# A change to a kernel

A Trainium2 kernel in Tile for eight cores. Each change is traced through the code before it is run; then its result is given, and at the end why.

## The inputs

From the reference program:

~~~python
kernel_name = 'mk_conv_seq_d1_conv_nchw256_4bc06a'
_drawn_inputs = setup_float32
def setup_float32(seed: int = 0):
    np.random.seed(seed)
    _w = jnp.asarray
    def _rec_inputs():
        import jax
        import jax.numpy as jnp
        _gk = jax.random.key(0)
        x = 7.22e-05 + 1 * jax.random.normal(jax.random.fold_in(_gk, 1), (32, 256, 32, 32), jnp.float32)
        return x
    x = _rec_inputs()
    def _L0_conv_setup():
        import jax, jax.numpy as jnp
        import numpy as np
        T_FRAME = 8
        BN_EPS = 1e-05
        def _conv1x1(x_flat, w, b):
            return jnp.einsum('oc,ncp->nop', w, x_flat) + b[None, :, None]
        key = jax.random.key(0)
        ks = jax.random.split(key, 9)
        N, C, H, W = (32, 256, 32, 32)
        scale = 1.0 / np.sqrt(C)
        return {'x': jax.random.normal(ks[0], (N, C, H, W), dtype=jnp.float32), 'w1': jax.random.normal(ks[1], (C, C), dtype=jnp.float32) * scale, 'b1': jax.random.normal(ks[2], (C,), dtype=jnp.float32) * 0.01, 'w2': jax.random.normal(ks[3], (C, C), dtype=jnp.float32) * scale, 'b2': jax.random.normal(ks[4], (C,), dtype=jnp.float32) * 0.01, 'w0': jax.random.normal(ks[5], (C, C), dtype=jnp.float32) * scale, 'b0': jax.random.normal(ks[6], (C,), dtype=jnp.float32) * 0.01, 'gamma': jax.random.normal(ks[7], (C,), dtype=jnp.float32) * 0.1 + 1.0, 'beta': jax.random.normal(ks[8], (C,), dtype=jnp.float32) * 0.01}
    _L0_conv_all = _L0_conv_setup()
    _L0_conv_in = {k: v for k, v in _L0_conv_all.items() if k in ('w1', 'b1', 'w2', 'b2', 'w0', 'b0', 'gamma', 'beta', )}
    del _L0_conv_all
    return {
        "x": x,
        "L0_conv_w1": _L0_conv_in["w1"],
        "L0_conv_b1": _L0_conv_in["b1"],
        "L0_conv_w2": _L0_conv_in["w2"],
        "L0_conv_b2": _L0_conv_in["b2"],
        "L0_conv_w0": _L0_conv_in["w0"],
        "L0_conv_b0": _L0_conv_in["b0"],
        "L0_conv_gamma": _L0_conv_in["gamma"],
        "L0_conv_beta": _L0_conv_in["beta"],
    }
def setup_float32(seed=0):
    import zlib
    import numpy as np
    out = dict(_drawn_inputs(seed))
    spreads = {}
    factors = {'L0_conv_b1': 8.0, 'L0_conv_b2': 8.0, 'L0_conv_b0': 8.0, 'L0_conv_beta': 8.0}
    for name, (base, spread) in spreads.items():
        noise = np.random.default_rng([zlib.crc32(name.encode()), seed]).standard_normal(out[name].shape)
        drawn = base * np.exp(spread * noise) if base else spread * noise
        out[name] = jnp.asarray(drawn.astype(out[name].dtype))
    for name, factor in factors.items():
        out[name] = (out[name] * factor).astype(out[name].dtype)
    return out
def setup_inputs():
    return {k: jnp.asarray(v).astype(jnp.bfloat16) for k, v in setup_float32(0).items()}
~~~

## The kernel

This version passes the check below.

~~~python
from concourse import bass, mybir
from concourse.libnrt import PhysicalAddress, logical_to_physical_core_id
from concourse.kernels.custom_comms.operand import get_peer_info
from concourse.masks import make_identity
BF = mybir.dt.bfloat16
F32 = mybir.dt.float32
ET = mybir.EngineType
ACT = mybir.ActivationFunctionType
ALU = mybir.AluOpType
P = 128
T = 8
NTOT = 32 * 1024
EPS = 1e-5
def input_shard_spec():
    return {"x": (("core_a", "core_b"), None, None, None)}
def route_to_rank0(arm):
    lg0 = arm.logical - arm.logical % 8
    p0 = PhysicalAddress.from_phys(
        logical_to_physical_core_id(lg0, arm.node_id_4, trn_type="TRN2"), node_id=arm.node_id_4)
    return get_peer_info(arm.pa, p0)
def kernel(tc, ins, outs):
    nc = tc.nc
    out = outs[0]
    x = ins["x"]
    GROUP = [list(range(8))]
    pid = nc.sync.partition_id()
    h = pid % 2
    xv = x.rearrange("f (c p) y z -> f p c (y z)", p=P)
    import contextlib
    es = contextlib.ExitStack()
    with es:
        keep = es.enter_context(tc.sbuf_pool(name="keep", bufs=1))
        ps = es.enter_context(tc.psum_pool(name="ps", bufs=1))
        w1 = keep.tile([P, 2, 256], BF, name="w1")
        w2 = keep.tile([P, 2, 256], BF, name="w2")
        w0 = keep.tile([P, 2, 256], BF, name="w0")
        xin = keep.tile([P, 2, T, 1024], BF, name="xin")
        vecs = keep.tile([6, P], BF, name="vecs")
        for w, nm in ((w1, "L0_conv_w1"), (w2, "L0_conv_w2")):
            nc.scalar.dma_start(out=w[:], in_=ins[nm].rearrange("(o p) c -> p o c", p=P))
        def load_x(f):
            nc.sync.dma_start(out=xin[:, :, f, 0:512], in_=xv[f][:, :, bass.ds(h * 512, 512)])
            nc.sync.dma_start(out=xin[:, :, f, 512:1024], in_=xv[f][:, :, bass.ds(512 - h * 512, 512)])
        load_x(0)
        nc.scalar.dma_start(out=w0[:], in_=ins["L0_conv_w0"].rearrange("(o p) c -> p o c", p=P))
        for i, nm in enumerate(("L0_conv_b1", "L0_conv_gamma", "L0_conv_beta")):
            nc.scalar.dma_start(out=vecs[2 * i:2 * i + 2, :], in_=ins[nm].rearrange("(o p) -> o p", p=P))
        ident = keep.tile([P, P], BF, name="ident")
        make_identity(nc, ident[:])
        ones = keep.tile([P, 1], F32, name="ones")
        nc.gpsimd.memset(ones[:], 1.0)
        UT = keep.tile([P, T, 4, 272], BF, name="UT")
        nc.gpsimd.memset(UT[:, :, :, 256:257], 1.0)
        Rall = keep.tile([P, T * 4], F32, name="Rall")
        p1 = tc.sbuf_pool(name="p1", bufs=1)
        p1e = p1.__enter__()
        pe = tc.sbuf_pool(name="pE", bufs=3)
        pE = pe.__enter__()
        xT = p1e.tile([P, T, 8, 272], BF, name="xT")
        nc.gpsimd.memset(xT[:, :, :, 256:257], 1.0)
        def tr_x(f):
            for c in range(2):
                nc.sync.dma_start_transpose(out=xT[:, f, :, c * P:(c + 1) * P], in_=xin[:, c, f, :])
        load_x(1)
        tr_x(0)
        for f in range(2, T):
            load_x(f)
            tr_x(f - 1)
        tr_x(T - 1)
        m_sb = keep.tile([P, 2, 256], BF, name="m_sb")
        r_sb = keep.tile([P, 2], F32, name="r_sb")
        w0T = keep.tile([P, 2, 256], BF, name="w0T")
        w0T32 = keep.tile([P, 2, 256], F32, name="w0T32")
        w0T2 = keep.tile([P, 256], F32, name="w0T2")
        vcol = keep.tile([P, 6], F32, name="vcol")
        b1c = keep.tile([P, 2], BF, name="b1c")
        def S_tile(name):
            return ps.tile([P, 2, 512], F32, name=name, tag="S", bufs=2)
        def u_tile(name, dt=F32, n=512):
            return ps.tile([P, n], dt, name=name, tag="u", bufs=2)
        def q_tile(name, dt=F32, n=512):
            return ps.tile([P, n], dt, name=name, tag="q", bufs=1)
        mp = S_tile("mp")
        for mh in range(2):
            for oh in range(2):
                nc.tensor.matmul(mp[:, mh, 0:256], lhsT=w1[:, oh, mh * P:(mh + 1) * P], rhs=w2[:, oh, :],
                                 start=oh == 0, stop=oh == 1)
        nc.vector.tensor_copy(m_sb[:], mp[:, :, 0:256])
        vp = q_tile("vp", BF, 1024)
        nc.tensor.transpose(vp[:, 0:6], vecs[:], ident[0:6, 0:6])
        nc.vector.tensor_copy(vcol[:], vp[:, 0:6])
        nc.vector.tensor_copy(b1c[:], vcol[:, 0:2])
        rp = q_tile("rp")
        for mh in range(2):
            for oh in range(2):
                nc.tensor.matmul(rp[:, mh:mh + 1], lhsT=w2[:, oh, mh * P:(mh + 1) * P], rhs=b1c[:, oh:oh + 1],
                                 start=oh == 0, stop=oh == 1)
        nc.vector.tensor_copy(r_sb[:], rp[:, 0:2])
        wp = u_tile("wp", BF, 1024)
        for c in range(2):
            for o in range(2):
                nc.tensor.transpose(wp[:, c * 256 + o * P:c * 256 + (o + 1) * P], w0[:, o, c * P:(c + 1) * P], ident[:])
        nc.vector.tensor_copy(w0T[:], wp[:, 0:512].rearrange("p (c o) -> p c o", c=2))
        nc.gpsimd.tensor_copy(w0T32[:], w0T[:])
        nc.gpsimd.tensor_scalar(w0T2[:], w0T32[:, 0, :], 2.0, None, ALU.mult)
        cov = ps.tile([P, 512], F32, name="cov", tag="cov", bufs=1)
        attn = [(0, 0)] + [(t - 1, t - 2) for t in range(2, T)]
        a_of = [0, 0] + list(range(1, 7))
        qs, Es = {}, {}
        def do_q(i):
            f1 = attn[i][0]
            q = pE.tile([P, 2, 512], BF, name=f"q{i}", tag="q")
            for half in range(2):
                qp = q_tile(f"qp{i}_{half}")
                for kh in range(2):
                    nc.tensor.matmul(qp[:], lhsT=m_sb[:, kh, half * P:(half + 1) * P], rhs=xin[:, kh, f1, 0:512],
                                     start=kh == 0, stop=kh == 1)
                nc.vector.tensor_scalar(q[:, half, :], qp[:], r_sb[:, half:half + 1], None, ALU.add)
            qs[i] = q
            Es[i] = pE.tile([P, 8, 512], BF, name=f"E{i}", tag="E")
        def do_S(i, jj):
            f2 = attn[i][1]
            sp = S_tile(f"sp{i}_{jj}")
            for k in range(2):
                j = 2 * jj + k
                for kh in range(2):
                    nc.tensor.matmul(sp[:, k, :], lhsT=xin[:, kh, f2, j * P:(j + 1) * P], rhs=qs[i][:, kh, :],
                                     start=kh == 0, stop=kh == 1)
            nc.scalar.activation(Es[i][:, 2 * jj:2 * jj + 2, :], sp[:], ACT.Exp, scale=1.0 / 16)
        def do_U(f, tb):
            E = Es[a_of[f]]
            up = u_tile(f"up{f}_{tb}")
            for j in range(8):
                nc.tensor.matmul(up[:, 0:257], lhsT=E[:, j, tb * P:(tb + 1) * P], rhs=xT[:, f, j, 0:257],
                                 start=j == 0, stop=j == 7)
            i = f * 4 + tb
            nc.vector.reciprocal(Rall[:, i:i + 1], up[:, 256:257])
            nc.vector.tensor_scalar(UT[:, f, tb, 0:256], up[:, 0:256], Rall[:, i:i + 1], None, ALU.mult)
        def do_cov(f, tb):
            first, last = (f, tb) == (0, 0), (f, tb) == (T - 1, 3)
            nc.tensor.matmul(cov[:, 0:257], lhsT=UT[:, f, tb, 0:P], rhs=UT[:, f, tb, 0:257], start=first, stop=last,
                             skip_group_check=True)
            nc.tensor.matmul(cov[:, 257:386], lhsT=UT[:, f, tb, P:256], rhs=UT[:, f, tb, P:257], start=first, stop=last,
                             skip_group_check=True)
        do_q(0)
        for jj in range(4):
            do_S(0, jj)
        pend = []
        for f in range(T):
            nxt = {0: 1}.get(f, f) if f != 1 else None
            if nxt is not None and nxt < 7:
                do_q(nxt)
            else:
                nxt = None
            for tb in range(4):
                if nxt is not None:
                    do_S(nxt, tb)
                do_U(f, tb)
                pend.append((f, tb))
                if len(pend) > 1:
                    do_cov(*pend.pop(0))
        while pend:
            do_cov(*pend.pop(0))
        pe.__exit__(None, None, None)
        p1.__exit__(None, None, None)
        tail = es.enter_context(tc.sbuf_pool(name="tail", bufs=1))
        recv = [tail.tile([P, T, 2, 512], BF, name=f"recv{r}") for r in range(1, 8)]
        gath = tail.tile([8, 516], F32, name="gath")
        pkt = keep.tile([1, 516], F32, name="pkt")
        covs = keep.tile([P, 386], F32, name="covs")
        U = keep.tile([P, T, 2, 512], BF, name="U")
        zout = U
        nc.vector.tensor_copy(covs[:, 0:193], cov[:, 0:193])
        nc.scalar.copy(covs[:, 193:386], cov[:, 193:386])
        pp = S_tile("pp")
        nc.tensor.matmul(pp[:, 0, 0:256], lhsT=covs[:, 0:128], rhs=w0T32[:, 0, :], start=True, stop=True)
        nc.tensor.matmul(pp[:, 1, 0:256], lhsT=covs[:, 257:385], rhs=w0T32[:, 1, :], start=True, stop=False)
        nc.tensor.matmul(pp[:, 1, 0:256], lhsT=covs[:, 128:256], rhs=w0T2[:], start=False, stop=True)
        prod = keep.tile([P, 2, 256], F32, name="prod")
        nc.vector.tensor_tensor(prod[:], pp[:, :, 0:256], w0T32[:], ALU.mult)
        rowp = q_tile("rowp")
        for c in range(2):
            nc.tensor.matmul(rowp[0:1, 256:512], lhsT=covs[:, (256, 385)[c]:(257, 386)[c]], rhs=w0T32[:, c, :],
                             start=c == 0, stop=c == 1)
        for c in range(2):
            nc.tensor.matmul(rowp[0:1, 0:256], lhsT=ones[:], rhs=prod[:, c, :], start=c == 0, stop=c == 1)
        nc.vector.memset(pkt[:, 512:516], 0.0)
        nc.vector.tensor_copy(pkt[:, 0:512], rowp[0:1, :])
        def do_tr(f):
            tp = u_tile(f"tp{f}", BF, 1024)
            for c in range(2):
                for tb in range(4):
                    nc.tensor.transpose(tp[:, c * 512 + tb * P:c * 512 + (tb + 1) * P], UT[:, f, tb, c * P:(c + 1) * P], ident[:])
            eng = nc.vector.tensor_copy if f % 2 == 0 else nc.scalar.copy
            eng(U[:, f].rearrange("p c t -> p (c t)"), tp[:])
        def do_Z(f):
            zp = S_tile(f"zp{f}")
            for o in range(2):
                for c in range(2):
                    nc.tensor.matmul(zp[:, o, :], lhsT=w0T[:, c, o * P:(o + 1) * P], rhs=U[:, f, c, :],
                                     start=c == 0, stop=c == 1)
            return zp
        ov = out.rearrange("(v t) (h p) y x -> v t p h (y x)", v=4, h=2)
        with tc.collective(replica_groups=GROUP, shared_outs=[gath[:]] + [r[:] for r in recv], sems=9) as cc:
            inc = cc.remote_dma_broadcast_einops(gath[:], pkt[:], remote_sem=cc.sems[8], repeat="R p f -> S (R p) f")
            cc.wait_inc(cc.sems[8], inc, acquire=[gath[:]])
            for f in range(T):
                do_tr(f)
            st = q_tile("st")
            for k in range(4):
                nc.tensor.matmul(st[:, k:k + 1], lhsT=gath[:, k * P:(k + 1) * P], rhs=ones[0:8, :], start=True, stop=True)
            sm = keep.tile([P, 16], F32, name="sm")
            nc.vector.tensor_scalar(sm[:, 0:4], st[:, 0:4], 1.0 / NTOT, None, ALU.mult)
            nc.vector.tensor_tensor(sm[:, 4:6], sm[:, 2:4], sm[:, 2:4], ALU.mult)
            nc.vector.tensor_tensor(sm[:, 6:8], sm[:, 0:2], sm[:, 4:6], ALU.subtract)
            nc.vector.tensor_scalar(sm[:, 6:8], sm[:, 6:8], 0.0, EPS, ALU.max, ALU.add)
            nc.scalar.activation(sm[:, 8:10], sm[:, 6:8], ACT.Sqrt)
            nc.vector.reciprocal(sm[:, 8:10], sm[:, 8:10])
            nc.vector.tensor_tensor(sm[:, 10:12], sm[:, 8:10], vcol[:, 2:4], ALU.mult)
            nc.vector.tensor_tensor(sm[:, 12:14], sm[:, 10:12], sm[:, 2:4], ALU.mult)
            nc.vector.tensor_tensor(sm[:, 12:14], vcol[:, 4:6], sm[:, 12:14], ALU.subtract)
            with tc.sbuf_pool(name="zt", bufs=3) as zpool:
                for f in range(T):
                    zp = do_Z(f)
                    zt = zpool.tile([P, 2, 512], BF, name=f"zt{f}", tag="zt")
                    for o in range(2):
                        nc.scalar.activation(zt[:, o, :], zp[:, o, :], ACT.Identity, bias=sm[:, 12 + o:13 + o],
                                             scale=sm[:, 10 + o:11 + o])
                    nc.vector.tensor_tensor(zout[:, f], zt[:], xin[:, :, f, 0:512], ALU.add)
                for arm in tc.SwitchCoreId([ET.Pool, ET.SP], n=256):
                    r = arm.logical % 8
                    if r == 0:
                        cc.wait_entry_barrier(synchronizes=[])
                        for k in range(T):
                            nc.sync.dma_start(out=ov[0, k][:, :, 0:512], in_=zout[:, k])
                        for k in range(T):
                            cc.wait_inc(cc.sems[k], 16 * 3 + 8 * 4, acquire=[y[:, k] for y in recv])
                            for s in range(1, 8):
                                nc.sync.dma_start(out=ov[s // 2, k][:, :, (s % 2) * 512:(s % 2) * 512 + 512], in_=recv[s - 1][:, k])
                    else:
                        i = route_to_rank0(arm)
                        for k in range(T):
                            cc.remote_dma(recv[r - 1][:, k], zout[:, k], remote_sem=cc.sems[k], pid=i.peer_pid,
                                          routing_id=i.peer_routing_id, dma_engine_mask=i.peer_dma_mask)
~~~

## The check

Each version is built for the chip and then run in the instruction-level simulator with its race detector on. The run must end, and the outputs must be finite and agree with the reference within bounds. A version can fail by a data race, a semaphore race, a deadlock, NaN or inf, wrong values, a read of memory that it has not written, or a refusal by the build. The simulator fills memory that was never written with NaN and refuses most reads of bytes that still belong to an earlier tile. Tile gives a tile its slot at its first write; tiles of one tag take their slots in the order in which the code first writes them, while other ready work may be reordered; a deadlock over slots is found when the kernel is built. The race detector takes semaphore waits and drains, with what follows from them, as order. Queue order serves between TensorE's matmuls and transposes, except in the row-tile case below; on another engine it does not order a compute instruction's write after an earlier compute instruction's read, whatever the distance. It also counts as data races, when nothing orders them, two engines on one PSUM bank and 32-partition quadrant, reads included; two matmuls from different row tiles of one tiling mode into one bank and quadrant; and two Pool instructions in which different Q7 cores both read or both write the same 16 partitions, the cores being counted from each operand's start partition. A wait on an engine's compute instruction covers its earlier compute instructions. Most reads of SBUF or PSUM bytes last written under another tensor's name are refused, padding included.

## Change 1, to the kernel above

~~~diff
--- before.py
+++ after.py
@@ -1,16 +1,21 @@
+import contextlib
 from concourse import bass, mybir
 from concourse.libnrt import PhysicalAddress, logical_to_physical_core_id
 from concourse.kernels.custom_comms.operand import get_peer_info
 from concourse.masks import make_identity
 BF = mybir.dt.bfloat16
 F32 = mybir.dt.float32
+F32R = mybir.dt.float32r
 ET = mybir.EngineType
 ACT = mybir.ActivationFunctionType
 ALU = mybir.AluOpType
+AX = mybir.AxisListType
 P = 128
 T = 8
 NTOT = 32 * 1024
 EPS = 1e-5
+GROUP = [list(range(8))]
+N_DMA_TR = 6
 def input_shard_spec():
     return {"x": (("core_a", "core_b"), None, None, None)}
 def route_to_rank0(arm):
@@ -20,225 +25,275 @@
     return get_peer_info(arm.pa, p0)
 def kernel(tc, ins, outs):
     nc = tc.nc
+    with contextlib.ExitStack() as es:
+        es.enter_context(tc.manual_schedule(engines={ET.PE, ET.Activation, ET.DVE}))
+        body(tc, nc, ins, outs, es)
+def body(tc, nc, ins, outs, es):
     out = outs[0]
     x = ins["x"]
-    GROUP = [list(range(8))]
     pid = nc.sync.partition_id()
     h = pid % 2
     xv = x.rearrange("f (c p) y z -> f p c (y z)", p=P)
-    import contextlib
-    es = contextlib.ExitStack()
-    with es:
-        keep = es.enter_context(tc.sbuf_pool(name="keep", bufs=1))
-        ps = es.enter_context(tc.psum_pool(name="ps", bufs=1))
-        w1 = keep.tile([P, 2, 256], BF, name="w1")
-        w2 = keep.tile([P, 2, 256], BF, name="w2")
-        w0 = keep.tile([P, 2, 256], BF, name="w0")
-        xin = keep.tile([P, 2, T, 1024], BF, name="xin")
-        vecs = keep.tile([6, P], BF, name="vecs")
-        for w, nm in ((w1, "L0_conv_w1"), (w2, "L0_conv_w2")):
-            nc.scalar.dma_start(out=w[:], in_=ins[nm].rearrange("(o p) c -> p o c", p=P))
-        def load_x(f):
-            nc.sync.dma_start(out=xin[:, :, f, 0:512], in_=xv[f][:, :, bass.ds(h * 512, 512)])
-            nc.sync.dma_start(out=xin[:, :, f, 512:1024], in_=xv[f][:, :, bass.ds(512 - h * 512, 512)])
-        load_x(0)
-        nc.scalar.dma_start(out=w0[:], in_=ins["L0_conv_w0"].rearrange("(o p) c -> p o c", p=P))
-        for i, nm in enumerate(("L0_conv_b1", "L0_conv_gamma", "L0_conv_beta")):
-            nc.scalar.dma_start(out=vecs[2 * i:2 * i + 2, :], in_=ins[nm].rearrange("(o p) -> o p", p=P))
-        ident = keep.tile([P, P], BF, name="ident")
-        make_identity(nc, ident[:])
-        ones = keep.tile([P, 1], F32, name="ones")
-        nc.gpsimd.memset(ones[:], 1.0)
-        UT = keep.tile([P, T, 4, 272], BF, name="UT")
-        nc.gpsimd.memset(UT[:, :, :, 256:257], 1.0)
-        Rall = keep.tile([P, T * 4], F32, name="Rall")
-        p1 = tc.sbuf_pool(name="p1", bufs=1)
-        p1e = p1.__enter__()
-        pe = tc.sbuf_pool(name="pE", bufs=3)
-        pE = pe.__enter__()
-        xT = p1e.tile([P, T, 8, 272], BF, name="xT")
-        nc.gpsimd.memset(xT[:, :, :, 256:257], 1.0)
-        def tr_x(f):
+    keep = es.enter_context(tc.sbuf_pool(name="keep", bufs=1))
+    ps = es.enter_context(tc.psum_pool(name="ps", bufs=1))
+    def S_tile(name):
+        return ps.tile([P, 2, 512], F32, name=name, tag="S", bufs=2)
+    def u_tile(name, dt=F32, n=512):
+        return ps.tile([P, n], dt, name=name, tag="u", bufs=2)
+    def q_tile(name, dt=F32, n=512):
+        return ps.tile([P, n], dt, name=name, tag="q", bufs=1)
+    w1 = keep.tile([P, 2, 256], BF, name="w1")
+    w2 = keep.tile([P, 2, 256], BF, name="w2")
+    w0 = keep.tile([P, 2, 256], BF, name="w0")
+    xin = keep.tile([P, 2, T, 1024], BF, name="xin")
+    vecs = keep.tile([6, P], BF, name="vecs")
+    def load_x(f):
+        nc.sync.dma_start(out=xin[:, :, f, 0:512], in_=xv[f][:, :, bass.ds(h * 512, 512)])
+        nc.sync.dma_start(out=xin[:, :, f, 512:1024], in_=xv[f][:, :, bass.ds(512 - h * 512, 512)])
+    def row(nm):
+        return ins[nm].rearrange("(o p) -> o p", p=P)
+    nc.scalar.dma_start(out=w1[:], in_=ins["L0_conv_w1"].rearrange("(o p) c -> p o c", p=P))
+    nc.gpsimd.dma_start(out=w2[:], in_=ins["L0_conv_w2"].rearrange("(o p) c -> p o c", p=P))
+    load_x(0)
+    nc.scalar.dma_start(out=vecs[0:2, :], in_=row("L0_conv_b1"))
+    nc.scalar.dma_start(out=vecs[2:4, :], in_=row("L0_conv_gamma"))
+    nc.scalar.dma_start(out=vecs[4:6, :], in_=row("L0_conv_beta"))
+    nc.scalar.dma_start(out=w0[:], in_=ins["L0_conv_w0"].rearrange("(o p) c -> p o c", p=P))
+    junk = keep.tile([P, 512], BF, name="junk")
+    nc.vector.memset(junk[:], 0.0)
+    warm = u_tile("warm")
+    for i in range(9):
+        nc.tensor.matmul(warm[:], lhsT=junk[:, 0:P], rhs=junk[:], start=True, stop=True)
+    ident = keep.tile([P, P], BF, name="ident")
+    make_identity(nc, ident[:])
+    ones = keep.tile([P, 1], F32, name="ones")
+    nc.gpsimd.memset(ones[:], 1.0)
+    onec = keep.tile([P, 2, 4], F32R, name="onec")
+    us4 = keep.tile([P, 2, 2, 4], F32R, name="us4")
+    nc.gpsimd.memset(onec[:], 0.0)
+    nc.gpsimd.memset(us4[:], 0.0)
+    for o in range(2):
+        nc.gpsimd.memset(onec[:, o, o:o + 1], 1.0)
+    sel = keep.tile([32, 4], F32, name="sel")
+    UT = keep.tile([P, T, 4, 272], BF, name="UT")
+    nc.gpsimd.memset(UT[:, :, :, 256:257], 1.0)
+    Rall = keep.tile([P, T * 4], F32, name="Rall")
+    U = keep.tile([P, T, 2, 512], BF, name="U")
+    zout = U
+    p1 = tc.sbuf_pool(name="p1", bufs=1)
+    p1e = p1.__enter__()
+    pe = tc.sbuf_pool(name="pE", bufs=3)
+    pE = pe.__enter__()
+    xT = p1e.tile([P, T, 8, 272], BF, name="xT")
+    nc.gpsimd.memset(xT[:, :, :, 256:257], 1.0)
+    def tr_x(f):
+        for c in range(2):
+            nc.sync.dma_start_transpose(out=xT[:, f, :, c * P:(c + 1) * P], in_=xin[:, c, f, :])
+    load_x(1)
+    tr_x(0)
+    for f in range(2, T):
+        load_x(f)
+        tr_x(f - 1)
+    tr_x(T - 1)
+    m_sb = keep.tile([P, 2, 256], BF, name="m_sb")
+    r_sb = keep.tile([P, 2], F32, name="r_sb")
+    w0T = keep.tile([P, 2, 256], BF, name="w0T")
+    w0R = keep.tile([P, 3, 256], F32R, name="w0R")
+    vcol = keep.tile([P, 6], F32, name="vcol")
+    b1c = keep.tile([P, 2], BF, name="b1c")
+    attn = [(0, 0)] + [(t - 1, t - 2) for t in range(2, T)]
+    a_of = [0, 0] + list(range(1, 7))
+    qs, Es = {}, {}
+    def q_mm(i):
+        f1 = attn[i][0]
+        qs[i] = pE.tile([P, 2, 512], BF, name=f"q{i}", tag="q")
+        Es[i] = pE.tile([P, 8, 512], BF, name=f"E{i}", tag="E")
+        for half in range(2):
+            qp = q_tile(f"qp{i}_{half}")
+            for kh in range(2):
+                nc.tensor.matmul(qp[:], lhsT=m_sb[:, kh, half * P:(half + 1) * P], rhs=xin[:, kh, f1, 0:512],
+                                 start=kh == 0, stop=kh == 1)
+            nc.vector.tensor_scalar(qs[i][:, half, :], qp[:], r_sb[:, half:half + 1], None, ALU.add)
+    def do_S(i, jj):
+        f2 = attn[i][1]
+        sp = S_tile(f"sp{i}_{jj}")
+        for k in range(2):
+            j = 2 * jj + k
+            for kh in range(2):
+                nc.tensor.matmul(sp[:, k, :], lhsT=xin[:, kh, f2, j * P:(j + 1) * P], rhs=qs[i][:, kh, :],
+                                 start=kh == 0, stop=kh == 1)
+        nc.scalar.activation(Es[i][:, 2 * jj:2 * jj + 2, :], sp[:], ACT.Exp, scale=1.0 / 16)
+    def do_U(f, tb):
+        E = Es[a_of[f]]
+        up = u_tile(f"up{f}_{tb}")
+        for j in range(8):
+            nc.tensor.matmul(up[:, 0:257], lhsT=E[:, j, tb * P:(tb + 1) * P], rhs=xT[:, f, j, 0:257],
+                             start=j == 0, stop=j == 7)
+        i = f * 4 + tb
+        nc.vector.reciprocal(Rall[:, i:i + 1], up[:, 256:257])
+        nc.vector.tensor_scalar(UT[:, f, tb, 0:256], up[:, 0:256], Rall[:, i:i + 1], None, ALU.mult)
+    cov = ps.tile([P, 512], F32, name="cov", tag="cov", bufs=1)
+    def do_cov(f, tb):
+        first, last = (f, tb) == (0, 0), (f, tb) == (T - 1, 3)
+        nc.tensor.matmul(cov[:, 0:257], lhsT=UT[:, f, tb, 0:P], rhs=UT[:, f, tb, 0:257], start=first, stop=last,
+                         skip_group_check=True)
+        nc.tensor.matmul(cov[:, 257:386], lhsT=UT[:, f, tb, P:256], rhs=UT[:, f, tb, P:257], start=False, stop=last,
+                         skip_group_check=True)
+    mp = S_tile("mp")
+    for mh in range(2):
+        for oh in range(2):
+            nc.tensor.matmul(mp[:, mh, 0:256], lhsT=w1[:, oh, mh * P:(mh + 1) * P], rhs=w2[:, oh, :],
+                             start=oh == 0, stop=oh == 1)
+    nc.vector.tensor_copy(m_sb[:, 0, :], mp[:, 0, 0:256])
+    nc.scalar.copy(m_sb[:, 1, :], mp[:, 1, 0:256])
+    vp = u_tile("vp", BF, 1024)
+    nc.tensor.transpose(vp[:, 0:6], vecs[:], ident[0:6, 0:6])
+    nc.vector.tensor_copy(b1c[:], vp[:, 0:2])
+    nc.vector.tensor_copy(vcol[:], vp[:, 0:6])
+    rp = u_tile("rp")
+    for mh in range(2):
+        for oh in range(2):
+            nc.tensor.matmul(rp[:, mh:mh + 1], lhsT=w2[:, oh, mh * P:(mh + 1) * P], rhs=b1c[:, oh:oh + 1],
+                             start=oh == 0, stop=oh == 1)
+    nc.vector.tensor_copy(r_sb[:], rp[:, 0:2])
+    q_mm(0)
+    do_S(0, 0)
+    do_S(0, 1)
+    wp = u_tile("wp", BF, 1024)
+    for c in range(2):
+        for o in range(2):
+            nc.tensor.transpose(wp[:, c * 256 + o * P:c * 256 + (o + 1) * P], w0[:, o, c * P:(c + 1) * P], ident[:])
+    nc.vector.tensor_copy(w0T[:], wp[:, 0:512].rearrange("p (c o) -> p c o", c=2))
+    nc.vector.tensor_copy(w0R[:, 0:2, :], w0T[:])
+    nc.vector.tensor_scalar(w0R[:, 2, :], w0T[:, 0, :], 2.0, None, ALU.mult)
+    nc.vector.tensor_reduce(sel[:], ident[0:32, 0:32].rearrange("p (r k) -> p k r", k=4), AX.X, ALU.add)
+    nc.vector.tensor_scalar(sel[:], sel[:], 1.0 / NTOT, None, ALU.mult)
+    do_S(0, 2)
+    do_S(0, 3)
+    q_mm(1)
+    s_frame = {0: 1, 2: 2, 3: 3, 4: 4, 5: 5, 6: 6}
+    pend = []
+    for f in range(T):
+        i = s_frame.get(f)
+        for tb in range(4):
+            if i is not None:
+                do_S(i, tb)
+            do_U(f, tb)
+            pend.append((f, tb))
+            if len(pend) > 1:
+                do_cov(*pend.pop(0))
+            if tb == 2 and f + 1 in s_frame and s_frame[f + 1] > 1:
+                q_mm(s_frame[f + 1])
+        if f < N_DMA_TR:
             for c in range(2):
-                nc.sync.dma_start_transpose(out=xT[:, f, :, c * P:(c + 1) * P], in_=xin[:, c, f, :])
-        load_x(1)
-        tr_x(0)
-        for f in range(2, T):
-            load_x(f)
-            tr_x(f - 1)
-        tr_x(T - 1)
-        m_sb = keep.tile([P, 2, 256], BF, name="m_sb")
-        r_sb = keep.tile([P, 2], F32, name="r_sb")
-        w0T = keep.tile([P, 2, 256], BF, name="w0T")
-        w0T32 = keep.tile([P, 2, 256], F32, name="w0T32")
-        w0T2 = keep.tile([P, 256], F32, name="w0T2")
-        vcol = keep.tile([P, 6], F32, name="vcol")
-        b1c = keep.tile([P, 2], BF, name="b1c")
-        def S_tile(name):
-            return ps.tile([P, 2, 512], F32, name=name, tag="S", bufs=2)
-        def u_tile(name, dt=F32, n=512):
-            return ps.tile([P, n], dt, name=name, tag="u", bufs=2)
-        def q_tile(name, dt=F32, n=512):
-            return ps.tile([P, n], dt, name=name, tag="q", bufs=1)
-        mp = S_tile("mp")
-        for mh in range(2):
-            for oh in range(2):
-                nc.tensor.matmul(mp[:, mh, 0:256], lhsT=w1[:, oh, mh * P:(mh + 1) * P], rhs=w2[:, oh, :],
-                                 start=oh == 0, stop=oh == 1)
-        nc.vector.tensor_copy(m_sb[:], mp[:, :, 0:256])
-        vp = q_tile("vp", BF, 1024)
-        nc.tensor.transpose(vp[:, 0:6], vecs[:], ident[0:6, 0:6])
-        nc.vector.tensor_copy(vcol[:], vp[:, 0:6])
-        nc.vector.tensor_copy(b1c[:], vcol[:, 0:2])
-        rp = q_tile("rp")
-        for mh in range(2):
-            for oh in range(2):
-                nc.tensor.matmul(rp[:, mh:mh + 1], lhsT=w2[:, oh, mh * P:(mh + 1) * P], rhs=b1c[:, oh:oh + 1],
-                                 start=oh == 0, stop=oh == 1)
-        nc.vector.tensor_copy(r_sb[:], rp[:, 0:2])
-        wp = u_tile("wp", BF, 1024)
+                nc.sync.dma_start_transpose(out=U[:, f, c].rearrange("p (b t) -> p b t", b=4),
+                                            in_=UT[:, f, :, c * P:(c + 1) * P])
+    pe.__exit__(None, None, None)
+    p1.__exit__(None, None, None)
+    tail = es.enter_context(tc.sbuf_pool(name="tail", bufs=1))
+    recv = [tail.tile([P, T, 2, 512], BF, name=f"recv{r}") for r in range(1, 8)]
+    gath = tail.tile([32, P], F32, name="gath")
+    zpool = es.enter_context(tc.sbuf_pool(name="zt", bufs=3))
+    pkt = keep.tile([4, P], F32, name="pkt")
+    covs = keep.tile([P, 386], F32R, name="covs")
+    prod = keep.tile([P, 2, 256], F32R, name="prod")
+    scr = keep.tile([P, 2], F32, name="scr")
+    def tr_mm(f):
+        tp = u_tile(f"tp{f}", BF, 1024)
+        for c in range(2):
+            for tb in range(4):
+                nc.tensor.transpose(tp[:, c * 512 + tb * P:c * 512 + (tb + 1) * P],
+                                    UT[:, f, tb, c * P:(c + 1) * P], ident[:])
+        return tp
+    def do_Z(f):
+        zp = S_tile(f"zp{f}")
+        for o in range(2):
+            for c in range(2):
+                nc.tensor.matmul(zp[:, o, :], lhsT=w0T[:, c, o * P:(o + 1) * P], rhs=U[:, f, c, :],
+                                 start=c == 0, stop=c == 1)
+        return zp
+    trs = list(range(N_DMA_TR, T))
+    tp_a = tr_mm(trs[0])
+    do_cov(*pend.pop(0))
+    assert not pend
+    nc.vector.tensor_copy(covs[:, 0:257], cov[:, 0:257])
+    nc.scalar.copy(covs[:, 257:386], cov[:, 257:386])
+    nc.scalar.copy(us4[:, 0, :, 2], cov[:, 256:386:129])
+    nc.scalar.copy(us4[:, 1, :, 3], cov[:, 256:386:129])
+    nc.scalar.activation(scr[:, 0:1], ones[:], ACT.Sqrt)
+    pp = S_tile("pp")
+    nc.tensor.matmul(pp[:, 0, 0:256], lhsT=covs[:, 0:128], rhs=w0R[:, 0, :], start=True, stop=True)
+    nc.tensor.matmul(pp[:, 1, 0:256], lhsT=covs[:, 257:385], rhs=w0R[:, 1, :], start=True, stop=False)
+    nc.tensor.matmul(pp[:, 1, 0:256], lhsT=covs[:, 128:256], rhs=w0R[:, 2, :], start=False, stop=True)
+    nc.vector.tensor_tensor(prod[:, 0, :], pp[:, 0, 0:256], w0R[:, 0, :], ALU.mult)
+    nc.vector.tensor_tensor(prod[:, 1, :], pp[:, 1, 0:256], w0R[:, 1, :], ALU.mult)
+    tp_b = tr_mm(trs[1])
+    rowp = q_tile("rowp")
+    n = 0
+    for kind in range(2):
         for c in range(2):
             for o in range(2):
-                nc.tensor.transpose(wp[:, c * 256 + o * P:c * 256 + (o + 1) * P], w0[:, o, c * P:(c + 1) * P], ident[:])
-        nc.vector.tensor_copy(w0T[:], wp[:, 0:512].rearrange("p (c o) -> p c o", c=2))
-        nc.gpsimd.tensor_copy(w0T32[:], w0T[:])
-        nc.gpsimd.tensor_scalar(w0T2[:], w0T32[:, 0, :], 2.0, None, ALU.mult)
-        cov = ps.tile([P, 512], F32, name="cov", tag="cov", bufs=1)
-        attn = [(0, 0)] + [(t - 1, t - 2) for t in range(2, T)]
-        a_of = [0, 0] + list(range(1, 7))
-        qs, Es = {}, {}
-        def do_q(i):
-            f1 = attn[i][0]
-            q = pE.tile([P, 2, 512], BF, name=f"q{i}", tag="q")
-            for half in range(2):
-                qp = q_tile(f"qp{i}_{half}")
-                for kh in range(2):
-                    nc.tensor.matmul(qp[:], lhsT=m_sb[:, kh, half * P:(half + 1) * P], rhs=xin[:, kh, f1, 0:512],
-                                     start=kh == 0, stop=kh == 1)
-                nc.vector.tensor_scalar(q[:, half, :], qp[:], r_sb[:, half:half + 1], None, ALU.add)
-            qs[i] = q
-            Es[i] = pE.tile([P, 8, 512], BF, name=f"E{i}", tag="E")
-        def do_S(i, jj):
-            f2 = attn[i][1]
-            sp = S_tile(f"sp{i}_{jj}")
-            for k in range(2):
-                j = 2 * jj + k
-                for kh in range(2):
-                    nc.tensor.matmul(sp[:, k, :], lhsT=xin[:, kh, f2, j * P:(j + 1) * P], rhs=qs[i][:, kh, :],
-                                     start=kh == 0, stop=kh == 1)
-            nc.scalar.activation(Es[i][:, 2 * jj:2 * jj + 2, :], sp[:], ACT.Exp, scale=1.0 / 16)
-        def do_U(f, tb):
-            E = Es[a_of[f]]
-            up = u_tile(f"up{f}_{tb}")
-            for j in range(8):
-                nc.tensor.matmul(up[:, 0:257], lhsT=E[:, j, tb * P:(tb + 1) * P], rhs=xT[:, f, j, 0:257],
-                                 start=j == 0, stop=j == 7)
-            i = f * 4 + tb
-            nc.vector.reciprocal(Rall[:, i:i + 1], up[:, 256:257])
-            nc.vector.tensor_scalar(UT[:, f, tb, 0:256], up[:, 0:256], Rall[:, i:i + 1], None, ALU.mult)
-        def do_cov(f, tb):
-            first, last = (f, tb) == (0, 0), (f, tb) == (T - 1, 3)
-            nc.tensor.matmul(cov[:, 0:257], lhsT=UT[:, f, tb, 0:P], rhs=UT[:, f, tb, 0:257], start=first, stop=last,
-                             skip_group_check=True)
-            nc.tensor.matmul(cov[:, 257:386], lhsT=UT[:, f, tb, P:256], rhs=UT[:, f, tb, P:257], start=first, stop=last,
-                             skip_group_check=True)
-        do_q(0)
-        for jj in range(4):
-            do_S(0, jj)
-        pend = []
+                if kind == 0:
+                    l, r = us4[:, o, c, :], w0R[:, c, o * P:(o + 1) * P]
+                else:
+                    l, r = onec[:, o, :], prod[:, c, o * P:(o + 1) * P]
+                nc.tensor.matmul(rowp[0:4, 0:P], lhsT=l, rhs=r, start=n == 0, stop=n == 7)
+                n += 1
+    nc.vector.tensor_copy(pkt[:], rowp[0:4, 0:P])
+    nc.scalar.copy(U[:, trs[0]].rearrange("p c t -> p (c t)"), tp_a[:])
+    nc.vector.tensor_copy(U[:, trs[1]].rearrange("p c t -> p (c t)"), tp_b[:])
+    ov = out.rearrange("(v t) (h p) y x -> v t p h (y x)", v=4, h=2)
+    with tc.collective(replica_groups=GROUP, shared_outs=[gath[:]] + [r[:] for r in recv], sems=T + 2) as cc:
+        inc = cc.remote_dma_broadcast_einops(gath[:], pkt[:], remote_sem=cc.sems[T + 1], repeat="R p f -> S (R p) f")
+        cc.wait_inc(cc.sems[T + 1], inc, acquire=[gath[:]])
+        zps = {0: do_Z(0), 1: do_Z(1)}
+        st = q_tile("st")
+        nc.tensor.matmul(st[:, 0:4], lhsT=gath[:], rhs=sel[:], start=True, stop=True)
+        sm = keep.tile([P, 16], F32, name="sm")
+        ex2, mean, msq, var, sd, a, b = (sm[:, 2 * i:2 * i + 2] for i in range(7))
+        nc.scalar.activation(msq, st[:, 2:4], ACT.Square)
+        nc.vector.tensor_copy(sm[:, 0:4], st[:, 0:4])
+        nc.vector.tensor_tensor(var, ex2, msq, ALU.subtract)
+        nc.vector.tensor_scalar(var, var, 0.0, EPS, ALU.max, ALU.add)
+        nc.scalar.activation(sd, var, ACT.Sqrt)
+        nc.vector.reciprocal(sd, sd)
+        nc.vector.tensor_tensor(a, sd, vcol[:, 2:4], ALU.mult)
+        nc.vector.scalar_tensor_tensor(b, a, -1.0, mean, ALU.mult, ALU.mult)
+        nc.vector.tensor_tensor(b, b, vcol[:, 4:6], ALU.add)
         for f in range(T):
-            nxt = {0: 1}.get(f, f) if f != 1 else None
-            if nxt is not None and nxt < 7:
-                do_q(nxt)
+            zp = zps.pop(f)
+            zt = zpool.tile([P, 2, 512], BF, name=f"zt{f}", tag="zt")
+            for o in range(2):
+                if o == 1 and f % 2 == 0:
+                    nc.vector.tensor_scalar(zt[:, o, :], zp[:, o, :], a[:, o:o + 1], b[:, o:o + 1], ALU.mult, ALU.add)
+                else:
+                    nc.scalar.activation(zt[:, o, :], zp[:, o, :], ACT.Identity, bias=b[:, o:o + 1], scale=a[:, o:o + 1])
+            nc.vector.tensor_tensor(zout[:, f], zt[:], xin[:, :, f, 0:512], ALU.add)
+            if f + 2 < T:
+                zps[f + 2] = do_Z(f + 2)
+        def sem_of(r, k):
+            return cc.sems[0 if r < 4 else T] if k == 0 else cc.sems[k]
+        for arm in tc.SwitchCoreId([ET.Pool, ET.SP], n=256):
+            r = arm.logical % 8
+            if r == 0:
+                cc.wait_entry_barrier(synchronizes=[])
+                def store(s, k):
+                    src = zout if s == 0 else recv[s - 1]
+                    nc.sync.dma_start(out=ov[s // 2, k][:, :, (s % 2) * 512:(s % 2) * 512 + 512], in_=src[:, k])
+                store(0, 0)
+                cc.wait_inc(sem_of(1, 0), 16 * 3, acquire=[y[:, 0] for y in recv[0:3]])
+                for s in range(1, 4):
+                    store(s, 0)
+                store(0, 1)
+                cc.wait_inc(sem_of(4, 0), 8 * 4, acquire=[y[:, 0] for y in recv[3:]])
+                for s in range(4, 8):
+                    store(s, 0)
+                for k in range(1, T):
+                    cc.wait_inc(cc.sems[k], 16 * 3 + 8 * 4, acquire=[y[:, k] for y in recv])
+                    for s in range(0 if k > 1 else 1, 8):
+                        store(s, k)
             else:
-                nxt = None
-            for tb in range(4):
-                if nxt is not None:
-                    do_S(nxt, tb)
-                do_U(f, tb)
-                pend.append((f, tb))
-                if len(pend) > 1:
-                    do_cov(*pend.pop(0))
-        while pend:
-            do_cov(*pend.pop(0))
-        pe.__exit__(None, None, None)
-        p1.__exit__(None, None, None)
-        tail = es.enter_context(tc.sbuf_pool(name="tail", bufs=1))
-        recv = [tail.tile([P, T, 2, 512], BF, name=f"recv{r}") for r in range(1, 8)]
-        gath = tail.tile([8, 516], F32, name="gath")
-        pkt = keep.tile([1, 516], F32, name="pkt")
-        covs = keep.tile([P, 386], F32, name="covs")
-        U = keep.tile([P, T, 2, 512], BF, name="U")
-        zout = U
-        nc.vector.tensor_copy(covs[:, 0:193], cov[:, 0:193])
-        nc.scalar.copy(covs[:, 193:386], cov[:, 193:386])
-        pp = S_tile("pp")
-        nc.tensor.matmul(pp[:, 0, 0:256], lhsT=covs[:, 0:128], rhs=w0T32[:, 0, :], start=True, stop=True)
-        nc.tensor.matmul(pp[:, 1, 0:256], lhsT=covs[:, 257:385], rhs=w0T32[:, 1, :], start=True, stop=False)
-        nc.tensor.matmul(pp[:, 1, 0:256], lhsT=covs[:, 128:256], rhs=w0T2[:], start=False, stop=True)
-        prod = keep.tile([P, 2, 256], F32, name="prod")
-        nc.vector.tensor_tensor(prod[:], pp[:, :, 0:256], w0T32[:], ALU.mult)
-        rowp = q_tile("rowp")
-        for c in range(2):
-            nc.tensor.matmul(rowp[0:1, 256:512], lhsT=covs[:, (256, 385)[c]:(257, 386)[c]], rhs=w0T32[:, c, :],
-                             start=c == 0, stop=c == 1)
-        for c in range(2):
-            nc.tensor.matmul(rowp[0:1, 0:256], lhsT=ones[:], rhs=prod[:, c, :], start=c == 0, stop=c == 1)
-        nc.vector.memset(pkt[:, 512:516], 0.0)
-        nc.vector.tensor_copy(pkt[:, 0:512], rowp[0:1, :])
-        def do_tr(f):
-            tp = u_tile(f"tp{f}", BF, 1024)
-            for c in range(2):
-                for tb in range(4):
-                    nc.tensor.transpose(tp[:, c * 512 + tb * P:c * 512 + (tb + 1) * P], UT[:, f, tb, c * P:(c + 1) * P], ident[:])
-            eng = nc.vector.tensor_copy if f % 2 == 0 else nc.scalar.copy
-            eng(U[:, f].rearrange("p c t -> p (c t)"), tp[:])
-        def do_Z(f):
-            zp = S_tile(f"zp{f}")
-            for o in range(2):
-                for c in range(2):
-                    nc.tensor.matmul(zp[:, o, :], lhsT=w0T[:, c, o * P:(o + 1) * P], rhs=U[:, f, c, :],
-                                     start=c == 0, stop=c == 1)
-            return zp
-        ov = out.rearrange("(v t) (h p) y x -> v t p h (y x)", v=4, h=2)
-        with tc.collective(replica_groups=GROUP, shared_outs=[gath[:]] + [r[:] for r in recv], sems=9) as cc:
-            inc = cc.remote_dma_broadcast_einops(gath[:], pkt[:], remote_sem=cc.sems[8], repeat="R p f -> S (R p) f")
-            cc.wait_inc(cc.sems[8], inc, acquire=[gath[:]])
-            for f in range(T):
-                do_tr(f)
-            st = q_tile("st")
-            for k in range(4):
-                nc.tensor.matmul(st[:, k:k + 1], lhsT=gath[:, k * P:(k + 1) * P], rhs=ones[0:8, :], start=True, stop=True)
-            sm = keep.tile([P, 16], F32, name="sm")
-            nc.vector.tensor_scalar(sm[:, 0:4], st[:, 0:4], 1.0 / NTOT, None, ALU.mult)
-            nc.vector.tensor_tensor(sm[:, 4:6], sm[:, 2:4], sm[:, 2:4], ALU.mult)
-            nc.vector.tensor_tensor(sm[:, 6:8], sm[:, 0:2], sm[:, 4:6], ALU.subtract)
-            nc.vector.tensor_scalar(sm[:, 6:8], sm[:, 6:8], 0.0, EPS, ALU.max, ALU.add)
-            nc.scalar.activation(sm[:, 8:10], sm[:, 6:8], ACT.Sqrt)
-            nc.vector.reciprocal(sm[:, 8:10], sm[:, 8:10])
-            nc.vector.tensor_tensor(sm[:, 10:12], sm[:, 8:10], vcol[:, 2:4], ALU.mult)
-            nc.vector.tensor_tensor(sm[:, 12:14], sm[:, 10:12], sm[:, 2:4], ALU.mult)
-            nc.vector.tensor_tensor(sm[:, 12:14], vcol[:, 4:6], sm[:, 12:14], ALU.subtract)
-            with tc.sbuf_pool(name="zt", bufs=3) as zpool:
-                for f in range(T):
-                    zp = do_Z(f)
-                    zt = zpool.tile([P, 2, 512], BF, name=f"zt{f}", tag="zt")
-                    for o in range(2):
-                        nc.scalar.activation(zt[:, o, :], zp[:, o, :], ACT.Identity, bias=sm[:, 12 + o:13 + o],
-                                             scale=sm[:, 10 + o:11 + o])
-                    nc.vector.tensor_tensor(zout[:, f], zt[:], xin[:, :, f, 0:512], ALU.add)
-                for arm in tc.SwitchCoreId([ET.Pool, ET.SP], n=256):
-                    r = arm.logical % 8
-                    if r == 0:
-                        cc.wait_entry_barrier(synchronizes=[])
-                        for k in range(T):
-                            nc.sync.dma_start(out=ov[0, k][:, :, 0:512], in_=zout[:, k])
-                        for k in range(T):
-                            cc.wait_inc(cc.sems[k], 16 * 3 + 8 * 4, acquire=[y[:, k] for y in recv])
-                            for s in range(1, 8):
-                                nc.sync.dma_start(out=ov[s // 2, k][:, :, (s % 2) * 512:(s % 2) * 512 + 512], in_=recv[s - 1][:, k])
-                    else:
-                        i = route_to_rank0(arm)
-                        for k in range(T):
-                            cc.remote_dma(recv[r - 1][:, k], zout[:, k], remote_sem=cc.sems[k], pid=i.peer_pid,
-                                          routing_id=i.peer_routing_id, dma_engine_mask=i.peer_dma_mask)
+                i = route_to_rank0(arm)
+                for k in range(T):
+                    cc.remote_dma(recv[r - 1][:, k], zout[:, k], remote_sem=sem_of(r, k), pid=i.peer_pid,
+                                  routing_id=i.peer_routing_id, dma_engine_mask=i.peer_dma_mask)
~~~

### Trace

1. The diff, in order.
- Imports, `F32R`, `AX`, `GROUP`, `N_DMA_TR = 6`; the body runs under `tc.manual_schedule` for PE, Activation and DVE.
- `w2` loads from the Pool queue; `junk`, and `warm` (tag u) with nine matmuls.
- `onec`, `us4` (F32R) and `sel` [32,4]; `U`, already in `keep`, moves up.
- `w0T32`, `w0T2` become `w0R` [P,3,256] F32R; `vp`, `rp` move to tag u.
- `do_q` becomes `q_mm`, hoisted to `tb == 2` of the previous frame.
- The second cov matmul takes `start=False`.
- U for frames 0..5 comes from DMA transposes, for 6 and 7 from PE.
- The packet is [4,128] and `gath` [32,128]; the statistics are rewritten.
- `sems=T + 2`; frame 0 uses two semaphores; zt is shared by ACT and DVE.

2. PSUM. S is 2×2 banks, u 2, q 1, cov 1: 8 banks, unchanged. With three engines held in written order, could a slot wait form a cycle? Tag u is written as warm, vp, rp, wp, up0_0 and on. Rp takes warm's slot, which has no reader; wp takes vp's, whose two DVE copies precede. At the end up7_2, up7_3, tp_a, tp_b: tp_a needs the DVE reads of up7_2, tp_b those of up7_3, all issued earlier. Both are live until the U copies, and no third u tile follows. Closed.

3. Tag q, one slot: qp0_0 is read by the DVE add before qp0_1 is written, and each add is printed straight after its matmuls. Then rowp, read by `nc.vector.tensor_copy(pkt[:], rowp[0:4, 0:P])`, then st. Tag S: pp, zp0, zp1, and zp2 is issued after the zt instructions of frame 0. PE needs nothing that DVE or ACT issue later.

4. E and q, three slots. E0 serves f = 0 and 1; E1 is written by `do_S(1, tb)` at f=0 and read at f=2. `q_mm(2)` comes at f=1, tb=2; E2 is written at f=2 and read at f=3. E3 reuses E0's slot, first written at f=3, after U(1,3). E6 is written at f=6 and read at f=7 (`a_of[7]` = 6). At f=1 `s_frame.get(1)` is None, so no S runs. Every E is filled before its reader on PE.

5. Cov bits. `start=first` on columns 0:257 clears the whole bank's written bits and sets its own columns. Does the second matmul at (0,0), with `start=False`, add to stale data? Its columns 257:386 have bits clear, so it overwrites, as the Trainium skill (PSUM) states for a matmul without the first flag. At (0,1) both add, and at (7,3) both add. This no longer clears the first group's bits. After the loop `pend` holds only (7,3); it is popped once and the assertion holds.

6. DMA transpose into U. Input `UT[:, f, :, c*P:(c+1)*P]` is [128,4,128], output [128,4,128]. With the relation the xT lines use, out[q,b,p] = in[p, b, q], so U[q,f,c,b*128+p] = UT[p,f,b,c*128+q]. The PE path puts the transpose of UT block tb at `c * 512 + tb * P`: the same layout. Block stride is 544 bytes, 17×32, and the dtype is 2-byte into SBUF from SP, as the Trainium skill (DMA) requires. All transposes issue from SP, so there is a single transposing stream. Columns 256 to 271 are not read. The 3-D input is the one form not used before; no printed rule rejects it.

7. Statistics. `us4[:, 0, :, 2]` takes cov columns 256 and 385 (256:386:129), two values per partition, matching [P,2]. With kind 0, l = us4[:, o, c, :] fills only row 2+o, adding w0·u over c. With kind 1, `onec[:, o, :]` has 1.0 in column o, filling row o with column sums of prod. Eight matmuls form one group, start at n=0, stop at n=7, in rowp[0:4,0:128]. The zero columns come from the memsets over the full `onec` and `us4`, so no unwritten byte is read.

8. pp[:,0] uses cov00; pp[:,1] uses cov11 (257:385) plus cov01 transposed times 2·w0T0 (`w0R[:, 2, :]`): the same quadratic form as before. Both operands are F32R in each matmul, and the writers (DVE, ACT, Pool) write F32R tiles.

9. `gath` row is 4r+k. `sel[p,k]` sums ident[p,4r+k] over r: one where p%4 = k, then scaled by 1/NTOT. st[:,0:2] is E[z²], st[:,2:4] the mean. msq is its square, var their difference, clamped at 0 plus EPS. sd goes through Sqrt and reciprocal; a = sd·gamma; b = −a·mean + beta. sm columns 0 to 13 are each written before being read.

10. Two engines on one PSUM bank: st is read by ACT (Square) and DVE (copy); cov by DVE and ACT. Is the pair ordered? Each pair lies within one tile, and Tile orders any two engines' accesses to one bank of a tensor. For zp, o=0 and o=1 are different banks, and likewise mp[:,0] and mp[:,1]. Closed.

11. WAR on U: DVE writes `zout[:, f]` after zt[f], which needs zp[f], which needs PE's reads of U[f]. Closed by data flow. The zt pool has 3 buffers and each is read by the following add.

12. Semaphores: indices 0..7, 8 = sems[T], 9 = sems[T+1]; T + 2 = 10 covers them. For k=0, ranks 1..3 raise sems[0], waited at 48; ranks 4..7 raise sems[8], waited at 32. The sum is the earlier 16*3+8*4. Does each of ranks 1..3 give 16 and each of 4..7 give 8? The printed lines do not show how `get_peer_info` sets `peer_dma_mask`; three of one kind and four of the other fits ranks 1..3 against 4..7. For k ≥ 1 the wait is the old total. Stores (0,0), (0,1), then s from 1 for k=1 and from 0 for k>1: each slice once.

13. Space. Keep is about 80.5 KB, recv 114688 B, gath 512, zt 6144: about 202 KB against about 212,800 B, some 10 KB spare. During attention, keep plus 34816 plus 30720 is lower.

14. Weighing: slot order, written bits, layouts and bank sharing close. What stays open is builder legality of F32R memsets and of the 3-D transpose input, and the split of increments by rank. The riskiest new access is the frame 0 read of recv after a wait on part of the senders; each wait acquires only the buffers of the ranks that raise its semaphore, and the 48 and 32 close it if those ranks give 16 and 8 each. The forecast is a pass.

Verdict before the run: it passes the check (chance of passing: 75 in 100).

### Result

The version was refused by the build.

~~~text
AssertionError: memset: ap has dtype dt.float32r, which MEMSET cannot write (the compiler back end fails NEFF generation with NCC_IXCG864, an ISA check); memset a float32 bitcast of the access pattern instead, ap.bitcast(dt.float32), which fills it with the constant's float32 bits (a float32r matmul truncates the low 12 mantissa bits of whatever the tile holds)
~~~

## Trying a fix

The message says that a MEMSET was given an access pattern of dtype float32r, which it cannot write. Change 1 declares `onec` and `us4` as F32R and then fills them with `nc.gpsimd.memset(onec[:], 0.0)`, `nc.gpsimd.memset(us4[:], 0.0)` and, twice, `nc.gpsimd.memset(onec[:, o, o:o + 1], 1.0)`. The first is reached first, and the other two lines have the same slip. Step 14 left the legality open without settling it. The tiles must stay F32R, since they stand against `w0R` and `prod` in the statistics matmuls, and their zeros must still be written. The repair has to write the same bytes through a float32 view. The remaining memsets write BF or F32 tiles (`junk`, `ones`, `UT`, `xT`) and need nothing.

~~~diff
--- before.py
+++ after.py
@@ -71,8 +71,8 @@
     onec = keep.tile([P, 2, 4], F32R, name="onec")
     us4 = keep.tile([P, 2, 2, 4], F32R, name="us4")
-    nc.gpsimd.memset(onec[:], 0.0)
-    nc.gpsimd.memset(us4[:], 0.0)
+    nc.gpsimd.memset(onec[:].bitcast(F32), 0.0)
+    nc.gpsimd.memset(us4[:].bitcast(F32), 0.0)
     for o in range(2):
-        nc.gpsimd.memset(onec[:, o, o:o + 1], 1.0)
+        nc.gpsimd.memset(onec[:, o, o:o + 1].bitcast(F32), 1.0)
     sel = keep.tile([32, 4], F32, name="sel")
     UT = keep.tile([P, T, 4, 272], BF, name="UT")
~~~

All three lines now memset as float32, the form that the message names, over the same bytes of the same tiles, so space and order do not change. Both 0.0 and 1.0 have zero low mantissa bits, so the float32r truncation leaves them exact. The refusal came early in the build and may have hidden another one: the three-dimensional transpose input, the small float32r matmuls, or a slot order. A pass is the likelier outcome. Chance of passing: 72 in 100.

The patched version was refused by the build.

~~~text
AssertionError: Input must optimize to a 2D shape: [[8704, 128], [272, 4], [1, 128]]
~~~

### A second try, on top of the first

The memset refusal is gone, and a refusal that it hid now shows. The message wants a transpose input that collapses to two dims. Its pattern is 128 partitions at step 8704, then 4 blocks at step 272, then 128 elements: `UT[:, f, :, c * P:(c + 1) * P]`, with 8704 = 8·4·272. The padded row of 272 exceeds the 128 elements taken, so the last two dims cannot merge. Change 1 brought this in, and step 6 left the form open. The `xT` transposes read contiguous rows of `xin` and put blocks in a three-dim output. A repair needs a contiguous run on the input side. Within one `tb`, both halves are adjacent, `UT[:, f, tb, 0:256]`, and its two blocks belong at `U[:, f, :, tb * P:(tb + 1) * P]`. Repacking UT instead would disturb the cov operand of 257 columns.

~~~diff
--- before.py
+++ after.py
@@ -186,7 +186,6 @@
                 q_mm(s_frame[f + 1])
         if f < N_DMA_TR:
-            for c in range(2):
-                nc.sync.dma_start_transpose(out=U[:, f, c].rearrange("p (b t) -> p b t", b=4),
-                                            in_=UT[:, f, :, c * P:(c + 1) * P])
+            for tb in range(4):
+                nc.sync.dma_start_transpose(out=U[:, f, :, tb * P:(tb + 1) * P], in_=UT[:, f, tb, 0:256])
     pe.__exit__(None, None, None)
     p1.__exit__(None, None, None)
~~~

The input is now 128 rows of 256 adjacent elements, and output[q, c, p] takes UT[p, f, tb, c·128 + q], the layout that the PE path writes. Four transposes per frame cover all 1024 columns once, 24 in all instead of 12, all from SP. Starts at multiples of 544 and 256 bytes stay multiples of 32. Space is unchanged. The small float32r matmuls and the split of increments by rank remain untried, so another fault may still show. Chance of passing: 70 in 100.

The patched version passed the check.

The run confirms both repairs together: the check passes, though the patched version was not run on a chip. The patch cures both faults for the check: the memsets write the same bytes through a float32 view, and each transpose reads one contiguous run. Every part of the change stays; the six frames use 24 transposes where the change wrote 12. No run tested the transpose hunk alone.

## Why change 1 failed

Two rules of the builder decide the case, and both come from its messages. MEMSET cannot write an access pattern of dtype float32r; a float32 bitcast of the same bytes is legal. The input of a DMA transpose must collapse to two dimensions. Neither is about slots, waits or values.

The old kernel had no float32r tile: `ones`, `covs`, `prod` and `w0T32` were F32, so its memsets met no such rule. The bytes of 0.0 and 1.0 have zero low 12 mantissa bits, so truncation in a float32r matmul loses nothing.

The old kernel also transposed with the DMA only from `xin[:, c, f, :]`, one contiguous run of 1024 elements per partition, and brought UT into U on PE. In UT a half of each of its four blocks is 128 elements out of a row of 272, so the four halves cannot merge into one run. Taking both halves of one block does give one run, and the layout of U is kept by the blocks of the output.

On a chip. The build refuses this version, so no program exists and nothing reaches a chip.

The trace in hindsight. Of the memsets over the full `onec` and `us4`, step 7 checked only that they leave no unwritten byte. Step 8 then listed Pool among the engines that "write F32R tiles" and took that as legal. Neither tested the operand dtype of MEMSET.

Step 6 saw that the three-dimensional input was "the one form not used before" and accepted it because "no printed rule rejects it". The build refused it once the memsets were mended. The two-dimensional input of the patched version builds and gives the right values.

Step 14 did name both points as open, yet weighed the read of `recv` as the riskiest new access and forecast a pass at 75. The code showed the exposure: `F32R` appears first in this change and goes straight to `nc.gpsimd.memset`, and the input of the `xT` transposes is contiguous where that of the new ones is not. The printed code gave the new combinations, and the rules came with the messages.

The counts of steps 2, 4 and 12 recount correctly, and the sizes of step 13 do to within half a kilobyte.

To carry over. When a change gives a tile the dtype float32r, check every instruction that writes it, memsets included: MEMSET cannot write a float32r access pattern, and a float32 bitcast of it is legal. When it adds a DMA transpose, check that the input collapses to two dimensions.
